# A change to a kernel

A Trainium2 kernel in raw Bass. Each change is traced through the code before it is run; then its result is given, and at the end why.

## The inputs

From the reference program:

~~~python
kernel_name = 'mk_metaformer_d1_conv_nchw128_r2_2fcd9e'
~~~

The reference program's inputs, by name, type and shape:

~~~text
x: float32 [4, 64, 32, 32]
L0_conv_offset_w: float32 [18, 64, 3, 3]
L0_conv_offset_b: float32 [18]
L0_conv_mask_w: float32 [9, 64, 3, 3]
L0_conv_mask_b: float32 [9]
L0_conv_weight: float32 [64, 64, 3, 3]
L0_conv_bn_gamma: float32 [64]
L0_conv_bn_beta: float32 [64]
L0_conv_bn_mean: float32 [64]
L0_conv_bn_var: float32 [64]
L0_ffn_sigma: float32 [16]
L0_ffn_phi: float32 [2048, 16]
L0_ffn_M_u: float32 [4, 3, 64, 64]
L0_ffn_M_phi_plus: float32 [4, 16, 64, 64]
L0_ffn_M_phi_minus: float32 [4, 16, 64, 64]
L0_ffn_log_weights: float32 [4]
L0_ffn_gumbel: float32 [4]
~~~

## The kernel

This version passes the check below. Parts that the changes do not touch are left out, as marked.

~~~python
import numpy as np
import concourse.bass as bass
from concourse import mybir
from contextlib import ExitStack
F32, F16, I32 = mybir.dt.float32, mybir.dt.float16, mybir.dt.int32
ALU, ACT, AX = mybir.AluOpType, mybir.ActivationFunctionType, mybir.AxisListType
P = 128
B, C, H, W = 4, 64, 32, 32
T = H * W
BP = B // 2
NJ = T // (2 * P)
NQ = BP * NJ
NR = 2 * NQ
BLK = 4
TAPS = 9
NOFF = 3 * TAPS
NCH = 32
ROW = 4 * C
SIDE = H + 1
PH, PW = H + 2, W + 2
K = 16
HALF = T // 2
BRANCHES = 4
HLEN = HALF + 2
HPAD = P + 2
HROW = HPAD + HALF + 2
START = 2
LN1_EPS, LN2_EPS, BN_EPS = 1e-6, 1e-5, 1e-5
U_SCALE = 32.0
PHI_SCALE = 256.0
# ... lines 31 to 36 stand in the diff
    with ctx:
        def sb(name, shape, dt=F32):
            return ctx.enter_context(nc.sbuf_tensor(name, shape, dt))
        def sem(name):
            return ctx.enter_context(nc.semaphore(name))
        def dram(name, shape, dt=F32):
            return nc.dram_tensor(name, shape, dt, kind="Internal").ap()
        def ap(a, offset, dims):
            return bass.AP(a.tensor, offset, dims)
# ... lines 46 to 54 stand in the diff
        ones = sb("ones", [K, P])
        off_bias = sb("off_bias", [P, NOFF])
        w_off_raw = sb("w_off_raw", [NOFF, C * TAPS])
        w_off_dup = sb("w_off_dup", [NOFF, TAPS, 2, C])
        w_off = sb("w_off", [P, TAPS, NCH])
        w_raw = sb("w_raw", [C, C * TAPS])
        w_scaled = sb("w_scaled", [C, TAPS * C])
        w_main = sb("w_main", [P, 5, C])
        bn_col = sb("bn_col", [C, 2])
        bn_row = sb("bn_row", [P, 4, C])
        x_both = sb("x_both", [P, 2 * BP * T])
        x_ch = x_both[:, 0:BP * T].rearrange("c (b t) -> c b t", b=BP)
        x_rev = x_both[:, BP * T:2 * BP * T].rearrange("c (b t) -> c b t", b=BP)
        x_tok = sb("x_tok", [P, NQ, 2, 2, C])
# ... lines 69 to 75 stand in the diff
        pos_i = sb("pos_i", [P, BLK, TAPS, 2], I32)
        corner = sb("corner", [P, BLK, TAPS, 2])
        frac = sb("frac", [P, BLK, TAPS, 2])
# ... lines 79 to 83 left out
        G = sb("G", [P, BLK, TAPS, ROW])
        V = sb("V", [P, 2, TAPS * C])
        n_store = sb("n_store", [P, NQ, 2, 2, C])
        vT = sb("vT", [P, 2, 5, P])
        expo = sb("expo", [P, 2, C])
        sil = sb("sil", [P, 2, C])
        cen = sb("cen", [P, 2, C])
        sq = sb("sq", [P, 2, C])
# ... lines 92 to 99 stand in the diff
        f_rows = sb("f_rows", [K, 2, 2, HROW], F16)
        f_diag = sb("f_diag", [K, K])
        sig = sb("sig", [P, 4, K])
        f_scale = sb("f_scale", [P, K])
        br = sb("br", [P, 10, BRANCHES])
        w_diag = sb("w_diag", [P, BRANCHES, 2, P])
        mu_raw = sb("mu_raw", [P, BRANCHES, 3 * C])
# ... lines 107 to 121 stand in the diff
            sem(n) for n in ("s_ident", "s_const", "s_woff", "s_w", "s_bn", "s_phi", "s_mats", "s_small"))
        zeroed, border_stored, padded_stored = sem("zeroed"), sem("border_stored"), [sem(f"padded_stored{i}") for i in range(BP)]
        table_stored = [sem(f"table_stored{i}") for i in range(BP)]
        x_reversed = sem("x_reversed")
        x_turned, x_copied, n_ready, n_turned, n_copied = (
            sem(n) for n in ("x_turned", "x_copied", "n_ready", "n_turned", "n_copied"))
        woff_ready, woff_turned, woff_copied = sem("woff_ready"), sem("woff_turned"), sem("woff_copied")
        w_ready, w_turned, w_copied = sem("w_ready"), sem("w_turned"), sem("w_copied")
        phi_turned, f_rows_ready, f_rows_stored = sem("phi_turned"), sem("f_rows_ready"), sem("f_rows_stored")
        diag_ready, f_scale_ready, f_scale_done = sem("diag_ready"), sem("f_scale_ready"), sem("f_scale_done")
        w_diag_ready, mats_summed = sem("w_diag_ready"), sem("mats_summed")
        mats_ready, mats_stored, mu_ready = sem("mats_ready"), sem("mats_stored"), sem("mu_ready")
        off_done, off_laid, off_turned, off_copied, mask_exp = (
            sem(n) for n in ("off_done", "off_laid", "off_turned", "off_copied", "mask_exp"))
        br_ready, br_exp = sem("br_ready"), sem("br_exp")
        idx_ready = sem("idx_ready")
        gathered = [sem(f"gathered{i}") for i in range(BLK)]
        v_ready = [sem(f"v_ready{i}") for i in range(2)]
        val_copied, y_done, y_exp, y_used, u_ready = (
            sem(n) for n in ("val_copied", "y_done", "y_exp", "y_used", "u_ready"))
        val_turned = sem("val_turned")
        u_turned, u_copied = sem("u_turned"), sem("u_copied")
        filt_loaded = [sem(f"filt_loaded{i}") for i in range(NSLOT)]
# ... lines 145 to 152 stand in the diff
        block = ctx.enter_context(nc.Block())
        @block.sync
        def _(sp):
            sp.dma_start(ident_swap[:], ident_in).then_inc(s_ident, 16)
            for bp in range(BP):
                sp.dma_start(x_ch[:, bp, :], ap(x, bp * 2 * C * T, [[T, P], [1, T]])).then_inc(s_x[bp], 16)
# ... lines 159 to 178 left out
            for bp in range(BP):
                sp.wait_ge(n_ready, bp + 1)
                for j in range(NJ):
                    for b2 in range(2):
                        b = 2 * bp + b2
                        dst = ap(padded, ((b * PH + 1 + H - 8 * (j + 1)) * PW + 1) * C, [[edge, 8], [2 * C, 16], [1, 2 * C]])
                        sp.dma_start(dst, n_store[:, 4 * bp + j, b2, :, :]).then_inc(padded_stored[bp], 16)
                sp.wait_ge(padded_stored[bp], 16 * 2 * NJ)
                for b in (2 * bp, 2 * bp + 1):
                    for cy in range(2):
# ... lines 189 to 217 stand in the diff
            pool.memset(zeros[:], 0.0).then_inc(zeroed, 1)
            pool.memset(n_pad[:], 0.0)
            pool.memset(w_off[:], 0.0).then_inc(zeroed, 1)
            pool.memset(uT[:, :, :, 0:1], 0.0).then_inc(zeroed, 1)
# ... lines 222 to 236 left out
        def _(dve):
# ... lines 238 to 242 left out
            def rsqrt(y, v, t):
                link(dve.tensor_scalar(t.bitcast(I32), v.bitcast(I32), 1, None, ALU.logical_shift_right))
                link(dve.tensor_scalar(y.bitcast(I32), t.bitcast(I32), -1.0, RSQRT_SEED, ALU.mult, ALU.add))
                for _ in range(3):
                    link(dve.scalar_tensor_tensor(t, y, -0.5, y, ALU.mult, ALU.mult))
                    link(dve.tensor_tensor(t, t, v, ALU.mult))
                    link(dve.scalar_tensor_tensor(y, t, 1.5, y, ALU.add, ALU.mult))
# ... lines 250 to 264 left out
            for bp in range(BP):
# ... lines 266 to 278 left out
                for p in range(2):
                    last = dve.tensor_copy(n_store[:, qs, :, 1 - p, :], n_tok[:, qs, p])
                last.then_inc(n_ready, 1)
            def offsets(bp):
# ... lines 283 to 289 stand in the diff
                m = mask[:, 4 * bp:4 * bp + 4].rearrange("s q k t -> s (q k t)")
                dve.wait_ge(mask_exp, bp + 1)
                link(dve.tensor_scalar(m, m, 1.0, None, ALU.add))
                link(dve.reciprocal(m, m))
            def positions(q, slot):
# ... lines 295 to 310 left out
                for cy in range(2):
                    dve.tensor_tensor(wts[:, slot, :, :, 2 * cy], my[:, cy], anti[:, :, :, 1], ALU.mult)
                    last = dve.tensor_tensor(wts[:, slot, :, :, 2 * cy + 1], my[:, cy], frac[:, :, :, 1], ALU.mult)
# ... lines 314 to 316 left out
            link(dve.tensor_reduce(br[:, 3, 0:1], br[:, 2, :], AX.X, ALU.max))
            dve.tensor_scalar(br[:, 4, :], br[:, 2, :], br[:, 3, 0:1], None, ALU.subtract).then_inc(br_ready, 1)
            for r in range(BRANCHES):
# ... lines 320 to 325 stand in the diff
            link(dve.tensor_reduce(br[:, 3, 3:4], br[:, 6, :], AX.X, ALU.max))
            link(dve.scalar_tensor_tensor(br[:, 7, :], br[:, 6, :], br[:, 3, 3:4], br[:, 8, :], ALU.is_ge, ALU.mult))
            link(dve.tensor_reduce(br[:, 3, 0:1], br[:, 7, :], AX.X, ALU.max))
# ... lines 329 to 331 left out
            for r in range(BRANCHES):
                for sign in range(2):
                    last = dve.tensor_scalar(w_diag[:, r, sign, :], ident, br[:, 9, r:r + 1], 1.0 - 2.0 * sign, ALU.mult, ALU.mult)
# ... lines 335 to 342 left out
            for par in range(2):
                row = f_rows[:, par, :, HPAD:HPAD + HALF]
                link(dve.tensor_scalar(row[:, 0, :], bank[par][0:K, :], f_max[:, 1:2], None, ALU.mult))
                last = dve.scalar_tensor_tensor(row[:, 1, :], bank[par][0:K, :], f_max[:, 1:2], row[:, 0, :], ALU.mult, ALU.subtract)
# ... lines 347 to 370 stand in the diff
            dve.scalar_tensor_tensor(f_scale[:], bank[4][:, 0:K], 1.0 / U_SCALE, sig[:, 3, :], ALU.mult, ALU.mult
                                     ).then_inc(f_scale_done, 1)
            offsets(1)
            masks(1)
            def weigh(q, slot, p, b2):
# ... lines 376 to 381 left out
                if b2 == 0:
                    dve.wait_ge(val_turned, START + 2 * q + p)
                dve.tensor_tensor(V[:, b2].rearrange("s (t c) -> s t c", c=C), G[:, k, :, 0:C], G[:, k, :, C:2 * C], ALU.add
                                  ).then_inc(v_ready[b2], 1)
            def finish(q, p):
# ... lines 387 to 394 stand in the diff
                dve.tensor_tensor(sil[:], y_ps.rearrange("s (b c) -> s b c", b=2), sil[:], ALU.mult).then_inc(y_used, 1)
                dve.wait_ge(y_used, START + r + 1)
                link(dve.tensor_tensor(x2, xs, sil[:], ALU.add))
                dve.sem_inc(dve_marks, 1)
                link(dve.tensor_reduce(st2[:, 0, :], x2, AX.X, ALU.add))
                link(dve.tensor_scalar(st2[:, 1, :], st2[:, 0, :], 1.0 / C, None, ALU.mult))
                link(dve.tensor_tensor(cen[:], x2, st2[:, 1, :].unsqueeze(2).broadcast_to([P, 2, C]), ALU.subtract))
                link(dve.tensor_tensor(sq[:], cen[:], cen[:], ALU.mult))
                link(dve.tensor_reduce(st2[:, 2, :], sq[:], AX.X, ALU.add))
# ... lines 404 to 413 stand in the diff
                for p in range(2):
                    weigh(q, slot, p, 0)
# ... lines 416 to 420 left out
                def link(ins, i=i, at0=at0):
                    steps[0] += 1
                    ins.then_inc(dve_step, 1)
                    dve.wait_ge(dve_step, steps[0] + per_loop * i)
# ... lines 425 to 432 left out
        def _(act):
# ... lines 434 to 438 left out
            for s in (u_copied, *conv_copied):
                act.sem_inc(s, START)
            for g in range(4):
                bp, jj = divmod(g, 2)
                act.wait_ge(x_turned, g + 1)
                act.copy(x_tok[:, 4 * bp + 2 * jj:4 * bp + 2 * jj + 2].rearrange("s q p b c -> s (q p b c)"),
                         bank[g][:]).then_inc(x_copied, 1)
# ... lines 446 to 462 stand in the diff
                    for p in range(2):
                        last = act.copy(n_pad[:, bp, 17 - 16 * jj:33 - 16 * jj, 2 - p:2 - p + W - 1:2],
                                        bank[2 * bp + jj][:, 256 * p:256 * p + 256].rearrange("c (y x) -> c y x", x=16))
                    last.then_inc(n_copied, 1)
            def lay_out_offsets(bp):
# ... lines 468 to 484 stand in the diff
            act.copy(w_main[0:C, 4, :], bank[6][0:C, 4 * C:5 * C]).then_inc(w_copied, 1)
            exp_masks(1)
# ... lines 487 to 493 stand in the diff
                act.wait_ge(val_turned, START + r + 1)
                for b2 in range(2):
                    act.copy(vT[:, b2, 0:4, :], val_ps[b2][:].rearrange("k (m s) -> k m s", m=4))
                act.copy(vT[0:C, :, 4, :], tail_ps[0:C, 0:256].rearrange("k (b s) -> k b s", b=2)).then_inc(val_copied, 1)
            def exp_y(r):
                act.wait_ge(y_done, r + 1)
                act.wait_ge(y_used, START + r)
                act.activation(expo[:], y_ps.rearrange("s (b c) -> s b c", b=2), ACT.Exp, scale=-1.0).then_inc(y_exp, 1)
            def copy_tokens(q, i):
                act.wait_ge(u_turned, START + 2 * q + i + 1)
                act.copy(uT[:, bass.ds(i, 1), q // NJ, 1 + P * (q % NJ):1 + P * (q % NJ) + P].rearrange("c o a -> c (o a)"),
                         val_ps[0][:, 0:P]).then_inc(u_copied, 1)
            act.wait_ge(f_scale_done, 1)
            with act.Fori(0, 2) as i:
# ... lines 508 to 539 stand in the diff
            for s in (val_turned, u_turned, *filt_used):
                pe.sem_inc(s, START)
            pe.wait_ge(s_ident, 16)
            for g in range(4):
                bp, jj = divmod(g, 2)
                if jj == 0:
                    pe.wait_ge(x_reversed, bp + 1)
                for j2 in range(2):
                    for p in range(2):
                        t = T - 255 - 256 * (2 * jj + j2) - p
                        last = pe.transpose(bank[g][:, P * (2 * j2 + p):P * (2 * j2 + p) + P], x_rev[:, bp, t:t + 255:2], ident)
                last.then_inc(x_turned, 1)
            pe.wait_ge(woff_ready, 1)
            for t in range(TAPS):
# ... lines 554 to 559 stand in the diff
                for jj in range(2):
                    for j2 in range(2):
                        for p in range(2):
                            last = pe.transpose(bank[2 * bp + jj][:, 256 * p + P * (1 - j2):256 * p + P * (1 - j2) + P],
                                                n_tok[:, 4 * bp + 2 * jj + j2, p].rearrange("s b c -> s (b c)"), ident)
                    last.then_inc(n_turned, 1)
            def convolve_offsets(bp):
# ... lines 567 to 582 stand in the diff
                if bp:
                    pe.wait_ge(off_copied, bp)
                for b2 in range(2):
                    for j2 in range(2):
# ... lines 587 to 604 stand in the diff
            pe.wait_ge(w_ready, 2)
            for m in range(5):
# ... lines 607 to 612 stand in the diff
            pe.wait_ge(s_mats, 16 * 6 * BRANCHES)
            for r in range(BRANCHES):
                for par in range(2):
                    if r:
                        pe.wait_ge(mats_ready, 2 * r - 1 + par)
# ... lines 618 to 625 left out
            def turn_values(r):
                for b2 in range(2):
                    pe.wait_ge(v_ready[b2], START + r + 1)
                pe.wait_ge(y_used, START + r)
                pe.wait_ge(u_copied, START + r)
                for b2 in range(2):
                    for m in range(4):
                        pe.transpose(val_ps[b2][:, P * m:P * m + P], V[:, b2, P * m:P * m + P], ident)
                    last = pe.transpose(tail_ps[0:C, P * b2:P * b2 + P], V[:, b2, 4 * P:4 * P + C], ident)
                last.then_inc(val_turned, 1)
            def convolve_values(r):
                pe.wait_ge(val_copied, r + 1)
                for b2 in range(2):
                    for m in range(5):
                        rows = min(P, (TAPS - 2 * m) * C + 1)
                        last = pe.matmul(y_ps[:, C * b2:C * b2 + C], vT[0:rows, b2, m, :], w_main[0:rows, m, :],
                                         start=(m == 0), stop=(m == 4))
                last.then_inc(y_done, 1)
            def turn_tokens(r):
                pe.wait_ge(u_ready, r + 1)
                pe.matmul(val_ps[0][:, 0:P], u_tok[:], swap, start=True, stop=True).then_inc(u_turned, 1)
            pe.wait_ge(w_copied, 1)
            pe.wait_ge(f_scale_done, 1)
            pe.wait_ge(zeroed, 3)
            with pe.Fori(0, 2) as i:
# ... lines 651 to 727 stand in the diff
_INS = ['x', 'L0_conv_offset_w', 'L0_conv_offset_b', 'L0_conv_mask_w', 'L0_conv_mask_b', 'L0_conv_weight',
        'L0_conv_bn_gamma', 'L0_conv_bn_beta', 'L0_conv_bn_mean', 'L0_conv_bn_var', 'L0_ffn_sigma', 'L0_ffn_phi',
        'L0_ffn_M_u', 'L0_ffn_M_phi_plus', 'L0_ffn_M_phi_minus', 'L0_ffn_log_weights', 'L0_ffn_gumbel']
def constants():
    s = P - 1 - np.arange(P)
    grid = np.zeros((P, 2 * NJ, NOFF), np.float32)
    for j in range(NJ):
        for p in range(2):
            for t in range(TAPS):
# ... lines 737 to 743 stand in the diff
    from concourse import mybir as _mybir
    from concourse.bass_utils import run_bass_kernel_spmd as _run
# ... lines 746 to 755 left out
~~~

## The check

Each version is built for the chip and then run in the instruction-level simulator with its race detector on. The run must end, and the outputs must be finite and agree with the reference within bounds. A version can fail by a data race, a semaphore race, a deadlock, NaN or inf, wrong values, a read of memory that it has not written, or a refusal by the build. The simulator fills memory that was never written with NaN and refuses most reads of bytes that still belong to an earlier tile. The race detector takes semaphore waits and drains, with what follows from them, as order. Queue order serves between TensorE's matmuls and transposes, except in the row-tile case below; on another engine it does not order a compute instruction's write after an earlier compute instruction's read, whatever the distance. It also counts as data races, when nothing orders them, two engines on one PSUM bank and 32-partition quadrant, reads included; two matmuls from different row tiles of one tiling mode into one bank and quadrant; and two Pool instructions in which different Q7 cores both read or both write the same 16 partitions, the cores being counted from each operand's start partition. A wait on an engine's compute instruction covers its earlier compute instructions. Most reads of SBUF or PSUM bytes last written under another tensor's name are refused, padding included.

## Change 1, to the kernel above

~~~diff
--- before.py
+++ after.py
@@ -31,6 +31,10 @@
 NSLOT = 4
 SEGS = [(0, HALF // 8), (HALF // 8, HALF // 4), (HALF // 4, HALF // 2), (HALF // 2, HALF)]
 RSQRT_SEED = float(0x5F3759DF)
+TAP_HALVES = (range(0, 5), range(5, 9))
+NCOL = P + 1
+WARM_UP = 6
+PASSES = [(n, tuple(range(n % NJ + 1))) for n in range(NQ - 1)] + [(NQ - 1, tuple(range(NJ - 1))), (NQ - 1, (NJ - 1,))]
 def metaformer_kernel(nc, x, offset_w, offset_b, mask_w, mask_b, weight, gamma, beta, mean, var,
                       sigma, phi, m_u, m_plus, m_minus, log_weights, gumbel, ident_in, grid_in, first_row_in, out):
     ctx = ExitStack()
@@ -46,9 +50,10 @@
         padded = dram("padded", [B, PH, PW, C])
         table = dram("corner_table", [B * SIDE * SIDE, ROW])
         hankel = dram("filter_rows", [K, 4, HROW], F16)
-        mix_d = dram("mix_matrices", [K, C, 4, 2, C])
-        ident_swap = sb("ident_swap", [P, 2, P])
+        mix_d = dram("mix_matrices", [K, C, 4, 3, C])
+        ident_swap = sb("ident_swap", [P, 3, P])
         ident, swap = ident_swap[:, 0, :], ident_swap[:, 1, :]
+        fold = ident_swap[:, 2, 0:C]
         grid = sb("grid", [P, 8, NOFF])
         first_row = sb("first_row", [P, NQ * BLK])
         zeros = sb("zeros", [P, PW * C // 16])
@@ -69,7 +74,7 @@
         n_tok = sb("n_tok", [P, NQ, 2, 2, C])
         n_pad = sb("n_pad", [P, BP, PH, PW])
         stat = sb("stat", [P, 6, 16])
-        off_ch = sb("off_ch", [2 * NCH, 2, 512])
+        off_ch = sb("off_ch", [P, 2, 512])
         offs = sb("offs", [P, NQ, BLK, NOFF])
         mask = sb("mask", [P, NQ, BLK, TAPS])
         pos = sb("pos", [P, BLK, TAPS, 2])
@@ -92,8 +97,8 @@
         st2 = sb("st2", [P, 6, 2])
         x2_tok = sb("x2_tok", [P, NR, 2, C])
         u_tok = sb("u_tok", [P, 2 * C])
-        u_hi = sb("u_hi", [P, NR, 2 * C], F16)
-        u_lo = sb("u_lo", [P, NR, 2 * C], F16)
+        u_hi = sb("u_hi", [P, NQ, 2, 2, C], F16)
+        u_lo = sb("u_lo", [P, NQ, 2, 2, C], F16)
         uT = sb("uT", [P, 2, BP, 1 + HALF])
         phi_sb = sb("phi_sb", [P, NJ, 2, K])
         f_max = sb("f_max", [K, 4])
@@ -107,15 +112,14 @@
         mu = sb("mu", [P, 4, 3, C])
         ring = sb("ring", [P, NSLOT * 2 * HLEN])
         ring_h = ring[:].bitcast(F16).rearrange("s (n p h c) -> s n p h c", n=NSLOT, p=2, h=2)
-        ring_m = sb("ring_m", [P, NSLOT, 2, 2, C])
+        ring_m = sb("ring_m", [P, NSLOT, 2 * 3 * C])
         u_conv = sb("u_conv", [P, 2, 2, 2, P])
-        o_raw = sb("o_raw", [P, 2, P])
-        o_sb = sb("o_sb", [C, 2, 2 * P])
+        o_sb = sb("o_sb", [P, 2, 2 * P])
         m_raw = ring[:, 0:BRANCHES * 2 * 8 * C].rearrange("d (r m k e) -> d r m k e", r=BRANCHES, m=2, k=8)
-        m_out = x_both[:].rearrange("d (k s p e) -> d k s p e", k=8, s=4, p=2)
+        m_out = x_both[:, 0:2 * 8 * 3 * C].rearrange("d (n k p e) -> d n k p e", n=2, k=8, p=3)
         bank = [ctx.enter_context(nc.psum_tensor(f"bank{i}", [P, 512], F32)) for i in range(8)]
         conv_ps, acc_ps = bank[0:2], bank[2:4]
-        val_ps, tail_ps, odd_ps = bank[4:6], bank[6], bank[7]
+        val_ps, tail_ps, off_ps = bank[4:6], bank[6], bank[7]
         y_ps = tail_ps[:, 256:256 + 2 * C]
         s_x = [sem(f"s_x{i}") for i in range(BP)]
         s_ident, s_const, s_woff, s_w, s_bn, s_phi, s_mats, s_small = (
@@ -145,8 +149,7 @@
         filt_used = [sem(f"filt_used{i}") for i in range(NSLOT)]
         conv_done = [sem(f"conv_done{i}") for i in range(2)]
         conv_copied = [sem(f"conv_copied{i}") for i in range(2)]
-        out_raw, odd_done, out_copied, out_stored = (
-            sem(n) for n in ("out_raw", "odd_done", "out_copied", "out_stored"))
+        out_copied, out_stored = sem("out_copied"), sem("out_stored")
         dve_step = sem("dve_step")
         pool_marks, pe_marks, dve_marks, act_marks = (sem(f"{n}_marks") for n in ("pool", "pe", "dve", "act"))
         N_SMALL = 3
@@ -189,29 +192,38 @@
                         sp.dma_start(ap(table, b * SIDE * SIDE * ROW + cy * 2 * C, [[SIDE * ROW, SIDE], [ROW, SIDE], [1, 2 * C]]),
                                      ap(padded, (b * PH + cy) * edge, [[edge, SIDE], [C, SIDE], [1, 2 * C]])
                                      ).then_inc(table_stored[bp], 16)
+            for i, m in enumerate((m_plus, m_minus)):
+                for kh in range(2):
+                    for r in range(BRANCHES):
+                        sp.dma_start(m_raw[C * kh:C * kh + C, r, i, :, :],
+                                      ap(m, (r * K + 8 * kh) * C * C, [[C, C], [C * C, 8], [1, C]])).then_inc(s_mats, 16)
+            for half in range(2):
+                for r in range(BRANCHES):
+                    sp.dma_start(mu_raw[C * half:C * half + C, r, :],
+                                  ap(m_u, r * 3 * C * C, [[C, C], [C * C, 3], [1, C]])).then_inc(s_mats, 16)
             sp.wait_ge(f_rows_ready, 1)
             sp.dma_start(ap(hankel, 0, [[4 * HROW, K], [1, 4 * HROW]]), f_rows[:].rearrange("k p h c -> k (p h c)")
                          ).then_inc(f_rows_stored, 16)
-            sp.wait_ge(mats_ready, 8)
-            for kh in range(2):
-                sp.dma_start(ap(mix_d, 8 * kh * C * 8 * C, [[8 * C, C], [C * 8 * C, 8], [1, 8 * C]]),
-                             m_out[C * kh:C * kh + C, :, :, :, :]).then_inc(mats_stored, 16)
+            for r in range(BRANCHES):
+                sp.wait_ge(mats_ready, 2 * (r + 1))
+                for kh in range(2):
+                    sp.dma_start(ap(mix_d, 8 * kh * C * 12 * C + (3 - r) * 3 * C, [[12 * C, C], [C * 12 * C, 8], [1, 3 * C]]),
+                                 m_out[C * kh:C * kh + C, r % 2].rearrange("d k p e -> d k (p e)")).then_inc(mats_stored, 16)
             sp.wait_ge(f_rows_stored, 16)
-            sp.wait_ge(mats_stored, 32)
-            for n in range(NQ):
-                j = n % NJ
-                ncol = 2 + P * (j + 1)
-                seg0, nseg = unit_ranges(j)
+            sp.wait_ge(mats_stored, 32 * BRANCHES)
+            for m, (n, j2s) in enumerate(PASSES):
+                ncol = 2 + P * (n % NJ - j2s[0] + 1)
+                seg0, nseg = unit_ranges(n % NJ)
                 with sp.Fori(0, 2) as i:
                     for kk in range(8):
                         slot = kk % NSLOT
-                        sp.wait_ge(filt_used[slot], START + 4 * n + 2 * i + kk // NSLOT)
+                        sp.wait_ge(filt_used[slot], START + 4 * m + 2 * i + kk // NSLOT)
                         k = 8 * i + kk
                         sp.dma_start(ring_h[:, slot].rearrange("s p h c -> s (p h) c")[:, :, 0:ncol],
                                      ap(hankel, k * 4 * HROW + HPAD - 2 - (P - 1), [[1, P], [HROW, 4], [1, ncol]])
                                      ).then_inc(filt_loaded[slot], 16)
-                        sp.dma_start(ring_m[:, slot, 0:nseg, :, :],
-                                     ap(mix_d, k * C * 8 * C + seg0 * 2 * C, [[0, 2], [8 * C, C], [1, nseg * 2 * C]])
+                        sp.dma_start(ring_m[:, slot, 0:(3 * nseg - 1) * C],
+                                     ap(mix_d, k * C * 12 * C + seg0 * 3 * C, [[C, 2], [12 * C, C], [1, (3 * nseg - 1) * C]])
                                      ).then_inc(filt_loaded[slot], 16)
         @block.gpsimd
         def _(pool):
@@ -283,7 +295,7 @@
                 dve.wait_ge(off_turned, bp + 1)
                 for b2 in range(2):
                     dst = offs[:, 4 * bp:4 * bp + 4, b2::2, :].rearrange("s (g j) p n -> s g (j p) n", g=2)
-                    src = odd_ps[:, 256 * b2:256 * b2 + 256].rearrange("s (m g n) -> s g m n", m=4, g=2)
+                    src = off_ps[:, 256 * b2:256 * b2 + 256].rearrange("s (m g n) -> s g m n", m=4, g=2)
                     last = dve.tensor_tensor(dst, grid[:].rearrange("s (g m) n -> s g m n", g=2), src[:, :, :, 0:NOFF], ALU.subtract)
                 last.then_inc(off_copied, 1)
             def masks(bp):
@@ -320,6 +332,24 @@
                 dve.memset(br[:, 8, r:r + 1], float(BRANCHES - r))
             rsqrt(sig[:, 1, :], sig[:, 0, :], sig[:, 2, :])
             link(dve.tensor_tensor(sig[:, 1, :], sig[:, 1, :], sig[:, 0, :], ALU.mult))
+            offsets(0)
+            masks(0)
+            positions(0, 0)
+            dve.wait_ge(s_w, 16)
+            dve.wait_ge(s_bn, 16 * 6)
+            bn = bn_row[C:C + 1]
+            tmp = expo[C:C + 1]
+            link(dve.tensor_scalar(bn_col[:, 1:2], bn_col[:, 1:2], BN_EPS, None, ALU.add))
+            rsqrt(st2[0:C, 0, 0:1], bn_col[:, 1:2], st2[0:C, 1, 0:1])
+            link(dve.tensor_tensor(bn_col[:, 0:1], bn_col[:, 0:1], st2[0:C, 0, 0:1], ALU.mult))
+            dve.tensor_scalar(w_scaled[:].rearrange("o (t c) -> o t c", t=TAPS),
+                              w_raw[:].rearrange("o (c t) -> o t c", t=TAPS), bn_col[:, 0:1], None, ALU.mult
+                              ).then_inc(w_ready, 1)
+            link(dve.tensor_scalar(bn[:, 3, :], bn[:, 3, :], BN_EPS, None, ALU.add))
+            rsqrt(tmp[:, 0, :], bn[:, 3, :], tmp[:, 1, :])
+            link(dve.tensor_tensor(bn[:, 0, :], bn[:, 0, :], tmp[:, 0, :], ALU.mult))
+            link(dve.tensor_tensor(bn[:, 2, :], bn[:, 2, :], bn[:, 0, :], ALU.mult))
+            dve.tensor_tensor(w_main[C:C + 1, 4, :], bn[:, 1, :], bn[:, 2, :], ALU.subtract).then_inc(w_ready, 1)
             dve.wait_ge(br_exp, 1)
             link(dve.reciprocal(br[:, 3, 2:3], br[:, 3, 1:2]))
             link(dve.tensor_scalar(br[:, 6, :], br[:, 5, :], br[:, 3, 2:3], None, ALU.mult))
@@ -347,24 +377,6 @@
             last.then_inc(f_rows_ready, 1)
             link(dve.reciprocal(f_max[:, 2:3], f_max[:, 1:2]))
             dve.tensor_scalar(f_diag[:], ident[0:K, 0:K], f_max[:, 2:3], None, ALU.mult).then_inc(diag_ready, 1)
-            offsets(0)
-            masks(0)
-            positions(0, 0)
-            dve.wait_ge(s_w, 16)
-            dve.wait_ge(s_bn, 16 * 6)
-            bn = bn_row[C:C + 1]
-            tmp = expo[C:C + 1]
-            link(dve.tensor_scalar(bn_col[:, 1:2], bn_col[:, 1:2], BN_EPS, None, ALU.add))
-            rsqrt(st2[0:C, 0, 0:1], bn_col[:, 1:2], st2[0:C, 1, 0:1])
-            link(dve.tensor_tensor(bn_col[:, 0:1], bn_col[:, 0:1], st2[0:C, 0, 0:1], ALU.mult))
-            dve.tensor_scalar(w_scaled[:].rearrange("o (t c) -> o t c", t=TAPS),
-                              w_raw[:].rearrange("o (c t) -> o t c", t=TAPS), bn_col[:, 0:1], None, ALU.mult
-                              ).then_inc(w_ready, 1)
-            link(dve.tensor_scalar(bn[:, 3, :], bn[:, 3, :], BN_EPS, None, ALU.add))
-            rsqrt(tmp[:, 0, :], bn[:, 3, :], tmp[:, 1, :])
-            link(dve.tensor_tensor(bn[:, 0, :], bn[:, 0, :], tmp[:, 0, :], ALU.mult))
-            link(dve.tensor_tensor(bn[:, 2, :], bn[:, 2, :], bn[:, 0, :], ALU.mult))
-            dve.tensor_tensor(w_main[C:C + 1, 4, :], bn[:, 1, :], bn[:, 2, :], ALU.subtract).then_inc(w_ready, 1)
             rsqrt(sig[:, 3, :], sig[:, 1, :], sig[:, 2, :])
             link(dve.tensor_tensor(sig[:, 3, :], sig[:, 3, :], sig[:, 1, :], ALU.mult))
             dve.wait_ge(f_scale_ready, 1)
@@ -387,8 +399,9 @@
                 r = 2 * q + p
                 xs = x_tok[:, bass.ds(q, 1), p].rearrange("s o b c -> s (o b) c")
                 x2 = x2_tok[:, bass.ds(r, 1)].rearrange("s o b c -> s (o b) c")
-                hi = u_hi[:, bass.ds(r, 1)].rearrange("s o c -> s (o c)")
-                lo = u_lo[:, bass.ds(r, 1)].rearrange("s o c -> s (o c)")
+                hi = u_hi[:, bass.ds(q, 1), :, p].rearrange("s o b c -> s (o b) c")
+                lo = u_lo[:, bass.ds(q, 1), :, p].rearrange("s o b c -> s (o b) c")
+                u = u_tok[:].rearrange("s (b c) -> s b c", b=2)
                 dve.wait_ge(y_exp, r + 1)
                 link(dve.tensor_scalar(expo[:], expo[:], 1.0, None, ALU.add))
                 link(dve.reciprocal(sil[:], expo[:]))
@@ -404,10 +417,10 @@
                 link(dve.tensor_scalar(st2[:, 3, :], st2[:, 2, :], 1.0 / C, LN2_EPS, ALU.mult, ALU.add))
                 rsqrt(st2[:, 4, :], st2[:, 3, :], st2[:, 5, :])
                 dve.wait_ge(u_turned, START + r)
-                link(dve.tensor_tensor(u_tok[:].rearrange("s (b c) -> s b c", b=2), cen[:],
+                link(dve.tensor_tensor(u, cen[:],
                                        st2[:, 4, :].unsqueeze(2).broadcast_to([P, 2, C]), ALU.mult))
-                link(dve.tensor_scalar(hi, u_tok[:], U_SCALE, None, ALU.mult))
-                dve.scalar_tensor_tensor(lo, u_tok[:], U_SCALE, hi, ALU.mult, ALU.subtract).then_inc(u_ready, 1)
+                link(dve.tensor_scalar(hi, u, U_SCALE, None, ALU.mult))
+                dve.scalar_tensor_tensor(lo, u, U_SCALE, hi, ALU.mult, ALU.subtract).then_inc(u_ready, 1)
             def step(q, slot, last=False):
                 if not last:
                     positions(q + 1, 1 - slot)
@@ -446,17 +459,6 @@
             act.wait_ge(woff_turned, 1)
             act.wait_ge(zeroed, 2)
             act.copy(w_off[:, :, 0:NOFF], bank[6][:, 0:TAPS * NOFF].rearrange("c (t n) -> c t n", t=TAPS)).then_inc(woff_copied, 1)
-            for i, m in enumerate((m_plus, m_minus)):
-                for kh in range(2):
-                    for r in range(BRANCHES):
-                        act.dma_start(m_raw[C * kh:C * kh + C, r, i, :, :],
-                                      ap(m, (r * K + 8 * kh) * C * C, [[C, C], [C * C, 8], [1, C]])).then_inc(s_mats, 16)
-            for half in range(2):
-                for r in range(BRANCHES):
-                    act.dma_start(mu_raw[C * half:C * half + C, r, :],
-                                  ap(m_u, r * 3 * C * C, [[C, C], [C * C, 3], [1, C]])).then_inc(s_mats, 16)
-            act.wait_ge(br_ready, 1)
-            act.activation(br[:, 5, :], br[:, 4, :], ACT.Exp, accum_out=br[:, 3, 1:2]).then_inc(br_exp, 1)
             def lay_out_normalised(bp):
                 for jj in range(2):
                     act.wait_ge(n_turned, 2 * bp + jj + 1)
@@ -468,17 +470,19 @@
                 act.wait_ge(off_done, bp + 1)
                 if bp:
                     act.wait_ge(off_turned, bp)
-                act.copy(off_ch[:, 0, :], val_ps[0][0:2 * NCH, :])
-                act.copy(off_ch[:, 1, :], val_ps[1][0:2 * NCH, :]).then_inc(off_laid, 1)
+                act.copy(off_ch[:, 0, :], val_ps[0][:])
+                act.copy(off_ch[:, 1, :], val_ps[1][:]).then_inc(off_laid, 1)
             def exp_masks(bp):
                 act.wait_ge(off_copied, bp + 1)
                 qs = slice(4 * bp, 4 * bp + 4)
                 act.activation(mask[:, qs].rearrange("s q k t -> s (q k) t"),
                                offs[:, qs].rearrange("s q k n -> s (q k) n")[:, :, 2 * TAPS:NOFF], ACT.Exp).then_inc(mask_exp, 1)
             lay_out_normalised(0)
+            act.wait_ge(br_ready, 1)
+            act.activation(br[:, 5, :], br[:, 4, :], ACT.Exp, accum_out=br[:, 3, 1:2]).then_inc(br_exp, 1)
             lay_out_offsets(0)
+            exp_masks(0)
             lay_out_normalised(1)
-            exp_masks(0)
             lay_out_offsets(1)
             act.wait_ge(w_turned, 1)
             act.copy(w_main[:, 0:4, :], bank[6][:, 0:4 * C].rearrange("k (t o) -> k t o", t=4))
@@ -487,7 +491,12 @@
             for r in range(BRANCHES):
                 for par in range(2):
                     act.wait_ge(mats_summed, 3 * r + par + 1)
-                    act.copy(m_out[:, :, 3 - r, par, :], bank[par][:].rearrange("d (k e) -> d k e", k=8)).then_inc(mats_ready, 1)
+                    if par == 0 and r >= 2:
+                        act.wait_ge(mats_stored, 32 * (r - 1))
+                    sums = bank[par][:].rearrange("d (k e) -> d k e", k=8)
+                    if par == 0:
+                        act.copy(m_out[:, r % 2, :, 2, :], sums)
+                    act.copy(m_out[:, r % 2, :, par, :], sums).then_inc(mats_ready, 1)
                 act.wait_ge(mats_summed, 3 * r + 3)
                 act.copy(mu[:, 3 - r].rearrange("d i e -> d (i e)"), bank[2][:, 0:3 * C]).then_inc(mu_ready, 1)
             def copy_values(r):
@@ -508,32 +517,38 @@
                 copy_values(i)
                 exp_y(i)
                 copy_tokens(0, i)
-            for n in range(NQ):
-                with act.Fori(0, 2) as i:
-                    actions = {}
-                    if n + 1 < NQ:
-                        actions = {VALUES_AT: lambda: copy_values(2 * n + 2 + i), Y_AT: lambda: exp_y(2 * n + 2 + i),
-                                   TOKENS_AT: lambda: copy_tokens(n + 1, i)}
+            def copy_products(m, kk, i):
+                for b2 in range(2):
+                    act.wait_ge(conv_done[b2], 16 * m + 8 * i + kk + 1)
+                    act.sem_inc(act_marks, 1)
+                    for src in range(2):
+                        half = slice(C * src, C * src + C)
+                        c = conv_ps[b2][half, :]
+                        first, stride = ((1, NCOL), (NCOL, 1 - NCOL))[src]
+                        c = bass.AP(c.tensor, c.offset + first, [c.ap[0], [stride, 2], [1, P]])
+                        last = act.activation(u_conv[half, kk % 2, b2], c, ACT.Copy, scale=f_scale[half, bass.ds(8 * i + kk, 1)])
+                    last.then_inc(conv_copied[b2], 1)
+            for m, (n, j2s) in enumerate(PASSES):
+                def half_pass(i):
+                    r = hosted(m, i)
                     for kk in range(8):
-                        act.wait_ge(conv_done[kk % 2], 8 * n + 4 * i + kk // 2 + 1)
-                        act.sem_inc(act_marks, 1)
-                        act.activation(u_conv[:, kk % 2].rearrange("c t p a -> c (t p a)"), conv_ps[kk % 2][:], ACT.Copy,
-                                       scale=f_scale[:, bass.ds(8 * i + kk, 1)]).then_inc(conv_copied[kk % 2], 1)
-                        if kk in actions:
-                            actions[kk]()
-                act.wait_ge(filt_used[NSLOT - 1], START + 4 * (n + 1))
-                act.copy(o_raw[:, 0, :], acc_ps[0][:, 0:P])
-                act.copy(o_raw[:, 1, :], acc_ps[1][:, 0:P]).then_inc(out_raw, 1)
-                if n:
-                    act.wait_ge(out_stored, 16 * n)
-                o = o_sb[:].rearrange("e b (a p) -> e b a p", p=2)
-                act.wait_ge(out_raw, n + 1)
-                act.copy(o[:, :, :, 0], o_raw[0:C])
-                act.wait_ge(odd_done, n + 1)
-                act.copy(o[:, :, :, 1], odd_ps[0:C, 0:2 * P].rearrange("e (b a) -> e b a", b=2)).then_inc(out_copied, 1)
-                act.wait_ge(out_copied, n + 1)
-                act.dma_start(ap(out, (n // NJ) * 2 * C * T + 2 * P * (n % NJ), [[T, C], [C * T, 2], [1, 2 * P]]),
-                              o_sb[:]).then_inc(out_stored, 16)
+                        copy_products(m, kk, i)
+                        if r is not None and kk == VALUES_AT:
+                            copy_values(r)
+                        if r is not None and kk == Y_AT:
+                            exp_y(r)
+                        if r is not None and kk == TOKENS_AT:
+                            copy_tokens(n + 1 if m < NQ - 2 else NQ - 1, r % 2 if isinstance(r, int) else i)
+                run_halves(act, m, half_pass)
+                if j2s[-1] == n % NJ:
+                    act.wait_ge(filt_used[NSLOT - 1], START + 4 * (m + 1))
+                    if n >= 2:
+                        act.wait_ge(out_stored, 16 * (n - 1))
+                    act.copy(o_sb[:, n % 2, :].rearrange("e (a p) -> e p a", p=2),
+                             acc_ps[n % 2][:, 0:2 * P].rearrange("e (p a) -> e p a", p=2)).then_inc(out_copied, 1)
+                    act.wait_ge(out_copied, n + 1)
+                    act.dma_start(ap(out, (n // NJ) * 2 * C * T + 2 * P * (n % NJ), [[T, P], [1, 2 * P]]),
+                                  o_sb[:, n % 2, :]).then_inc(out_stored, 16)
             act.wait_ge(out_stored, 16 * NQ)
         @block.tensor
         def _(pe):
@@ -554,6 +569,8 @@
                 last = pe.transpose(bank[6][:, NOFF * t:NOFF * t + NOFF], w_off_dup[:, t].rearrange("o h c -> o (h c)"),
                                     ident[0:NOFF, 0:NOFF])
             last.then_inc(woff_turned, 1)
+            for _ in range(WARM_UP):
+                pe.matmul(off_ps[:], ident, x_ch[:, 0, 0:512], start=True, stop=True)
             def turn_normalised(bp):
                 pe.wait_ge(n_ready, bp + 1)
                 pe.wait_ge(x_copied, 2 * (bp + 1))
@@ -567,16 +584,22 @@
                 if bp:
                     pe.wait_ge(off_laid, bp)
                 pe.wait_ge(n_copied, 2 * (bp + 1))
-                for t in range(TAPS):
-                    dy, dx = divmod(t, 3)
-                    for jj in range(2):
-                        for b2 in range(2):
-                            half = slice(C * b2, C * b2 + C)
-                            y0, x0 = 18 - 16 * jj - dy, 2 - dx
-                            a = n_pad[half, bp, y0:y0 + 16, x0:x0 + W - 1:2]
-                            a = bass.AP(a.tensor, a.offset, [a.ap[0], [1, 2], *a.ap[1:]])
-                            last = pe.matmul(val_ps[b2][NCH * jj:NCH * jj + NCH, :], w_off[half, t, :], a,
-                                             start=(t == 0), stop=(t == TAPS - 1))
+                pe.wait_ge(woff_copied, 1)
+                for t in range(len(TAP_HALVES[0])):
+                    for b2 in range(2):
+                        for tg in range(2):
+                            if t == len(TAP_HALVES[tg]):
+                                continue
+                            tap = TAP_HALVES[tg][t]
+                            dy, dx = divmod(tap, 3)
+                            for jj in range(2):
+                                half = slice(C * b2, C * b2 + C)
+                                y0, x0 = 18 - 16 * jj - dy, 2 - dx
+                                a = n_pad[half, bp, y0:y0 + 16, x0:x0 + W - 1:2]
+                                a = bass.AP(a.tensor, a.offset, [a.ap[0], [1, 2], *a.ap[1:]])
+                                group = NCH * (2 * tg + jj)
+                                last = pe.matmul(val_ps[b2][group:group + NCH, :], w_off[half, tap, :], a,
+                                                 start=(t == 0), stop=(tap == TAP_HALVES[tg][-1]))
                 last.then_inc(off_done, 1)
             def turn_offsets(bp):
                 pe.wait_ge(off_laid, bp + 1)
@@ -587,18 +610,11 @@
                         for p in range(2):
                             col = 64 * (4 * b2 + 2 * j2 + p)
                             src = 256 * (1 - p) + P * (1 - j2)
-                            last = pe.transpose(odd_ps[:, col:col + 64], off_ch[:, b2, src:src + P], ident[0:64, 0:64])
+                            last = pe.matmul(off_ps[:, col:col + 64], off_ch[:, b2, src:src + P], fold, start=True, stop=True)
                 last.then_inc(off_turned, 1)
             turn_normalised(0)
-            pe.wait_ge(woff_copied, 1)
             convolve_offsets(0)
             turn_offsets(0)
-            pe.wait_ge(s_phi, 16)
-            pe.wait_ge(n_copied, 2)
-            for par in range(2):
-                for j in range(NJ):
-                    last = pe.transpose(bank[par][0:K, P * j:P * j + P], phi_sb[:, j, par, :], ident)
-            last.then_inc(phi_turned, 1)
             turn_normalised(1)
             convolve_offsets(1)
             turn_offsets(1)
@@ -607,6 +623,11 @@
                 rows = min(P, (TAPS - 2 * m) * C)
                 last = pe.transpose(bank[6][0:rows, C * m:C * m + C], w_scaled[:, P * m:P * m + rows], ident[0:C, 0:C])
             last.then_inc(w_turned, 1)
+            pe.wait_ge(s_phi, 16)
+            for par in range(2):
+                for j in range(NJ):
+                    last = pe.transpose(bank[par][0:K, P * j:P * j + P], phi_sb[:, j, par, :], ident)
+            last.then_inc(phi_turned, 1)
             pe.wait_ge(diag_ready, 1)
             pe.matmul(val_ps[0][:, 0:K], ones[:], f_diag[:], start=True, stop=True).then_inc(f_scale_ready, 1)
             pe.wait_ge(w_diag_ready, 1)
@@ -651,77 +672,83 @@
                 turn_values(i)
                 convolve_values(i)
                 turn_tokens(i)
-            for n in range(NQ):
+            for m, (n, j2s) in enumerate(PASSES):
                 bp, j = divmod(n, NJ)
                 seg0, nseg = unit_ranges(j)
+                acc = acc_ps[n % 2]
+                opens, closes = j2s[0] == 0, j2s[-1] == j
                 ranges = [(s, max(SEGS[s][0], P * j) - P * j, min(SEGS[s][1], P * j + P) - P * j)
                           for s in range(seg0, seg0 + nseg)]
                 def convolve(kk, i):
                     slot = kk % NSLOT
-                    pe.wait_ge(filt_loaded[slot], 32 * (4 * n + 2 * i + kk // NSLOT + 1))
-                    pe.wait_ge(conv_copied[kk % 2], START + 8 * n + 4 * i + kk // 2)
-                    for src in range(2):
-                        dst = conv_ps[kk % 2][:, P * src:P * src + P]
-                        dst = bass.AP(dst.tensor, dst.offset, [dst.ap[0], [P * (3 - 2 * src), 2], [1, P]])
-                        for j2 in range(j + 1):
-                            c0 = 2 + P * (j - j2)
+                    pe.wait_ge(filt_loaded[slot], 32 * (4 * m + 2 * i + kk // NSLOT + 1))
+                    for b2 in range(2):
+                        pe.wait_ge(conv_copied[b2], START + 16 * m + 8 * i + kk)
+                        for j2 in j2s:
+                            c0 = 1 + P * (j - j2)
                             for e, (u, part) in enumerate(((u_hi, 0), (u_hi, 1), (u_lo, 0))):
-                                h = ring_h[:, slot, 0, part, c0:c0 + P]
-                                h = bass.AP(h.tensor, h.offset, [h.ap[0], [2 * HLEN - src, 2], [1, P]])
-                                last = pe.matmul(dst, u[:, 2 * (NJ * bp + j2) + src, :], h,
-                                                 start=(j2 == 0 and e == 0), stop=(j2 == j and e == 2))
-                    last.then_inc(conv_done[kk % 2], 1)
+                                h = ring_h[:, slot, :, part, c0:c0 + NCOL]
+                                last = pe.matmul(conv_ps[b2][:, 0:2 * NCOL].rearrange("c (t a) -> c t a", t=2),
+                                                 u[:, NJ * bp + j2, b2].rearrange("s p c -> s (p c)"), h,
+                                                 start=(j2 == j2s[0] and e == 0), stop=(j2 == j2s[-1] and e == 2))
+                        last.then_inc(conv_done[b2], 1)
                 def mix(kk, i):
                     slot = kk % NSLOT
-                    pe.wait_ge(conv_copied[kk % 2], START + 8 * n + 4 * i + kk // 2 + 1)
+                    for b2 in range(2):
+                        pe.wait_ge(conv_copied[b2], START + 16 * m + 8 * i + kk + 1)
                     pe.sem_inc(pe_marks, 1)
-                    for par in range(2):
-                        for s, a0, a1 in ranges:
-                            for p in range(2):
-                                for b2 in range(2):
-                                    half = slice(C * b2, C * b2 + C)
-                                    last = pe.matmul(acc_ps[b2][C * p:C * p + C, a0:a1], ring_m[half, slot, s - seg0, par, :],
-                                                     u_conv[half, kk % 2, par, p, a0:a1], start=False, stop=False,
-                                                     skip_group_check=True)
-                    last.then_inc(filt_used[slot], 1)
-                if n:
-                    pe.wait_ge(out_raw, n)
-                    if n >= 2:
-                        pe.wait_ge(out_copied, n - 1)
-                    pe.matmul(odd_ps[0:C, 0:2 * P], ident[:, C:P], o_raw[:].rearrange("e b a -> e (b a)"),
-                              start=True, stop=True).then_inc(odd_done, 1)
-                pe.wait_ge(u_copied, START + 2 * n + 2)
-                for p in range(2):
-                    for b2 in range(2):
-                        pe.matmul(acc_ps[b2][C * p:C * p + C, 0:P], x2_tok[:, 2 * n + p, b2, :], swap,
-                                  start=True, stop=False, skip_group_check=True)
-                for lag in range(3):
+                    start = not closes and kk == 0 and isinstance(i, int) and i == 0
                     for s, a0, a1 in ranges:
                         for p in range(2):
-                            src, shift = (p - lag) % 2, (p - lag) // 2
-                            a = 1 + P * j + shift
+                            for b2 in range(2):
+                                first = ((s - seg0) * 3 + p) * C
+                                last = pe.matmul(acc[C * b2:C * b2 + C, P * p + a0:P * p + a1], ring_m[:, slot, first:first + C],
+                                                 u_conv[:, kk % 2, b2, p, a0:a1], start=start, stop=False,
+                                                 skip_group_check=True)
+                    last.then_inc(filt_used[slot], 1)
+                if opens and n >= 2:
+                    pe.wait_ge(out_copied, n - 1)
+                if closes:
+                    pe.wait_ge(u_copied, START + 2 * n + 2)
+                    for p in range(2):
+                        pe.matmul(acc[:, P * p:P * p + P], x2_tok[:, 2 * n + p].rearrange("s b c -> s (b c)"), swap,
+                                  start=opens, stop=False, skip_group_check=True)
+                    for lag in range(3):
+                        (src, shift), (src1, shift1) = [((p - lag) % 2, (p - lag) // 2) for p in range(2)]
+                        for s, a0, a1 in ranges:
                             for b2 in range(2):
                                 half = slice(C * b2, C * b2 + C)
-                                pe.matmul(acc_ps[b2][C * p:C * p + C, a0:a1], mu[half, s, lag, :],
-                                          uT[half, src, bp, a + a0:a + a1], start=False, stop=False, skip_group_check=True)
-                with pe.Fori(0, 2) as i:
-                    actions = {}
-                    if n + 1 < NQ:
-                        actions = {VALUES_AT: lambda: turn_values(2 * n + 2 + i), Y_AT: lambda: convolve_values(2 * n + 2 + i),
-                                   TOKENS_AT: lambda: turn_tokens(2 * n + 2 + i)}
+                                u = uT[half, src, bp, 1 + P * j + shift + a0:1 + P * j + shift + a1]
+                                u = bass.AP(u.tensor, u.offset, [u.ap[0], [(src1 - src) * BP * (1 + HALF) + shift1 - shift, 2], u.ap[-1]])
+                                pe.matmul(acc[half, 0:2 * P].rearrange("e (p a) -> e p a", p=2)[:, :, a0:a1], mu[half, s, lag, :], u,
+                                          start=False, stop=False, skip_group_check=True)
+                def half_pass(i):
+                    r = hosted(m, i)
                     for kk in range(8):
                         convolve(kk, i)
                         if kk:
                             mix(kk - 1, i)
-                        if kk in actions:
-                            actions[kk]()
+                        if r is not None and kk == VALUES_AT:
+                            turn_values(r)
+                        if r is not None and kk == Y_AT:
+                            convolve_values(r)
+                        if r is not None and kk == TOKENS_AT:
+                            turn_tokens(r)
                     mix(7, i)
-            pe.wait_ge(out_raw, NQ)
-            pe.wait_ge(out_copied, NQ - 1)
-            pe.matmul(odd_ps[0:C, 0:2 * P], ident[:, C:P], o_raw[:].rearrange("e b a -> e (b a)"),
-                      start=True, stop=True).then_inc(odd_done, 1)
+                run_halves(pe, m, half_pass)
 LINKS_PER_STEP = 61
 VALUES_AT, Y_AT, TOKENS_AT = 1, 3, 7
+def hosted(m, i):
+    if m < NQ - 2:
+        return 2 * m + 2 + i
+    return {(NQ - 2, 1): NR - 2, (NQ - 1, 0): NR - 1}.get((m, i))
+def run_halves(engine, m, body):
+    if m < NQ - 2:
+        with engine.Fori(0, 2) as i:
+            body(i)
+    else:
+        for i in range(2):
+            body(i)
 def unit_ranges(j):
     hit = [s for s, (a, b) in enumerate(SEGS) if a < P * (j + 1) and b > P * j]
     return hit[0], len(hit)
@@ -737,7 +764,7 @@
                 grid[:, 2 * j + p, 2 * t] = H + 1 - (8 * j + s // 16 + t // 3)
                 grid[:, 2 * j + p, 2 * t + 1] = W + 1 - (2 * (s % 16) + p + t % 3)
     first = np.array([(2 * (q // NJ) + k % 2) * SIDE * SIDE for q in range(NQ) for k in range(BLK)], np.float32)
-    return {"ident": np.stack([np.eye(P), np.eye(P)[::-1]], 1).astype(np.float32), "grid": grid, "first_row": np.tile(first, (P, 1))}
+    return {"ident": np.stack([np.eye(P), np.eye(P)[::-1], np.tile(np.eye(C), (2, 2))], 1).astype(np.float32), "grid": grid, "first_row": np.tile(first, (P, 1))}
 def kernel(**inputs):
     import numpy as _np
     import concourse.bacc as _bacc
~~~

### Trace

1. The diff, in order.
   - Constants: TAP_HALVES, NCOL=129, WARM_UP=6, and PASSES, with NQ=8, NJ=4 and nine passes.
   - mix_d gets three blocks. ident_swap gets a fold plane. off_ch widens to 128 partitions, and u_hi/u_lo are re-laid.
   - ring_m becomes 384 columns per slot. o_raw goes and o_sb gets two halves. m_out becomes two slots in x_both.
   - odd_ps becomes off_ps (bank7). out_raw and odd_done go.
   - SP: m_raw and mu_raw loads arrive here. There are four rounds of mix_d stores on mats_stored, then a filter loop over PASSES.
   - DVE: offsets(0), masks(0), positions(0,0) and the bn work move before br_exp. hi/lo views change.
   - ACT: the order changes; m_out gets a third block and a slot wait. There are new copy_products, and output copies into o_sb[:, n % 2].
   - PE: warm-up matmuls, four-group offset convolution, fold matmuls, phi turned later, one accumulator bank per n, combined mix.
   - constants() adds the fold plane.

2. Do the warm-up matmuls read x_ch before it lands? They follow `pe.wait_ge(x_reversed, bp + 1)` for both bp. x_rev is made from x_ch, so its producer needs the load first, though its lines are left out. They write bank7, next written by PE itself in turn_offsets. ACT later overwrites x_both through m_out, but only after mats_summed, which PE signals after the warm-up.

3. Can the new order deadlock?
   - DVE offsets(0) needs off_turned 1. That needs off_laid 1 from ACT, and ACT's lay_out_offsets(0) sits behind br_ready, which DVE gives before offsets(0).
   - masks(0) needs mask_exp 1. ACT's exp_masks(0) needs only off_copied 1.
   - PE's w_ready 2 comes from DVE before diag_ready, and the phi transposes come before PE waits diag_ready.
   - ACT's exp_masks(1) needs off_copied 2, which DVE gives after f_scale_done. That needs PE but no further ACT work.
   No cycle is seen.

4. Bank reuse: phi transposes write banks 0 and 1. Their last reader was ACT's lay_out_normalised(0), covered by n_copied 2 in convolve_offsets(0). The bank 4 matmul for f_scale follows off_laid 2 in turn_offsets(1). Both close.

5. Offset convolution: groups sit at partitions 0, 32, 64 and 96. tg=0 uses taps 0-4 and tg=1 taps 5-8, so t=4 skips tg=1. Each group is its own quadrant, so each start clears only its own bits. All four quadrants of both banks are written before off_ch reads them. For a given b2 every group uses the same row half, and val_ps[b2] separates the row tiles by bank. fold sums partitions k and k+64, which adds the tap halves.

6. s_mats: 2·2·4 + 2·4 = 24 DMAs, and the wait is 16·6·4 = 384 = 24·16. The count agrees.

7. m_out slots. ACT, for r=2 and par=0, waits `act.wait_ge(mats_stored, 32 * (r - 1))`, that is 32, then overwrites slot 0. SP issues two stores for r at mats_ready 2(r+1), each adding 16.
   - Trip r=0: mats_ready 2, SP issues S0a and S0b.
   - Trip r=1: ACT writes slot 1 with no store wait, mats_ready reaches 4, and SP issues S1a and S1b with only `sp.wait_ge(mats_ready, 4)` before them.
   Is something making S0 finish before S1 begins? No SP line waits on mats_stored until the full 128. So when ACT stands at 32, all four stores may be in flight and up to 64 increments can arrive.
   The Trainium skill's DMA page says completion is not FIFO per issuing engine, and that two DMAs in flight on one semaphore can fill each other's count. S1's increments can therefore meet the wait of 32 while S0a still reads slot 0. At r=3 the wait of 64 likewise has the r=2 stores possibly outstanding, because those are issued once ACT reaches mats_ready 6. This is a wait that different increments can meet. The earlier code waited once for the full 32, with nothing else able to count.

8. The output has the same form. At n=2 ACT waits out_stored 16 with stores 0 and 1 both issued and no wait between them. At n=7 it waits 96 with seven stores issued. Store 1 can meet store 0's share. The old wait 16·n covered every issued store. This comes later in the run than step 7.

9. ring_m: the load covers (3·nseg−1)·C columns. The largest read is ((nseg−1)·3+1)·C + C, the same end. The source end is seg0·3C + C + (3·nseg−1)·C ≤ 12C. Each segment of `mix_d` holds M0,M1,M0; half 0 starts at its first block and half 1 starts one block later, which matches the swapped parity written into u_conv. That closes.

10. conv_ps: PE waits conv_copied START+16m+8i+kk, the count after every previous kk, so the bank is free. u_conv slot kk%2 is overwritten after conv_done of kk, which PE issues after mix(kk−2). The ACT reads reach columns 1..128 and 129..256 of the 258 written. filt_used gains four per slot per pass, matching 4·m.

11. Accumulator starts. For n=0, `pe.matmul(acc[:, P * p:P * p + P], ..., start=opens` runs with p=0 on columns 0-127, then p=1 on columns 128-255 of one bank, both over all quadrants. Does the second start hurt the first? The Trainium skill's PSUM page says first_mm clears the written bits of the whole 2 KiB bank on the quadrants written. So the bits of columns 0-127 are cleared, and the following mu matmuls with start=False overwrite x2 there on first touch instead of adding. The even half of the output would lose its residual. mix with start=True in pass 7 repeats this across p and across segments, losing products of kk=0. This shows only in the final comparison.

12. Weighing. Two kinds of fault stand.
    - The partial waits on mats_stored (step 7) and out_stored (step 8) can be met by increments from different in-flight DMAs. The first is reached in the setup phase, before the main loop.
    - The repeated starts in one bank (step 11) give wrong values, seen only at the end.
    A detector that checks semaphore waits should stop at mats_stored first. If it treats stores of one queue as ordered, the wrong values remain. The forecast is a semaphore race.

Verdict before the run: it fails with a semaphore race (chance of passing: 13 in 100).

### Result

The version failed with a semaphore race.

~~~text
SemaphoreRace: Activation (I-3750) waits for semaphore $137 mats_stored >= 32, which can be met by SP (I-132) (incremented it to 16), SP (I-133) (incremented it to 32) and also by SP (I-135) (incremented it to 48), SP (I-136) (incremented it to 64): on hardware the wait may pass after either.
~~~

## Trying a fix

Step 7 found it: Activation's wait for 32 at r=2 should count SP I-132 and I-133, but round 1's I-135 and I-136 share `mats_stored`. Each `m_out` slot needs its own count; step 8's `out_stored` likewise. Step 11's repeated starts also need one clear per bank.

~~~diff
--- before.py
+++ after.py
@@ -135,5 +135,5 @@
         diag_ready, f_scale_ready, f_scale_done = sem("diag_ready"), sem("f_scale_ready"), sem("f_scale_done")
         w_diag_ready, mats_summed = sem("w_diag_ready"), sem("mats_summed")
-        mats_ready, mats_stored, mu_ready = sem("mats_ready"), sem("mats_stored"), sem("mu_ready")
+        mats_ready, mats_stored, mu_ready = sem("mats_ready"), [sem(f"mats_stored{i}") for i in range(2)], sem("mu_ready")
         off_done, off_laid, off_turned, off_copied, mask_exp = (
             sem(n) for n in ("off_done", "off_laid", "off_turned", "off_copied", "mask_exp"))
@@ -150,5 +150,5 @@
         conv_done = [sem(f"conv_done{i}") for i in range(2)]
         conv_copied = [sem(f"conv_copied{i}") for i in range(2)]
-        out_copied, out_stored = sem("out_copied"), sem("out_stored")
+        out_copied, out_stored = sem("out_copied"), [sem(f"out_stored{i}") for i in range(2)]
         dve_step = sem("dve_step")
         pool_marks, pe_marks, dve_marks, act_marks = (sem(f"{n}_marks") for n in ("pool", "pe", "dve", "act"))
@@ -209,7 +209,8 @@
                 for kh in range(2):
                     sp.dma_start(ap(mix_d, 8 * kh * C * 12 * C + (3 - r) * 3 * C, [[12 * C, C], [C * 12 * C, 8], [1, 3 * C]]),
-                                 m_out[C * kh:C * kh + C, r % 2].rearrange("d k p e -> d k (p e)")).then_inc(mats_stored, 16)
+                                 m_out[C * kh:C * kh + C, r % 2].rearrange("d k p e -> d k (p e)")).then_inc(mats_stored[r % 2], 16)
             sp.wait_ge(f_rows_stored, 16)
-            sp.wait_ge(mats_stored, 32 * BRANCHES)
+            for s in mats_stored:
+                sp.wait_ge(s, 16 * BRANCHES)
             for m, (n, j2s) in enumerate(PASSES):
                 ncol = 2 + P * (n % NJ - j2s[0] + 1)
@@ -493,5 +494,5 @@
                     act.wait_ge(mats_summed, 3 * r + par + 1)
                     if par == 0 and r >= 2:
-                        act.wait_ge(mats_stored, 32 * (r - 1))
+                        act.wait_ge(mats_stored[r % 2], 32 * (r // 2))
                     sums = bank[par][:].rearrange("d (k e) -> d k e", k=8)
                     if par == 0:
@@ -544,11 +545,12 @@
                     act.wait_ge(filt_used[NSLOT - 1], START + 4 * (m + 1))
                     if n >= 2:
-                        act.wait_ge(out_stored, 16 * (n - 1))
+                        act.wait_ge(out_stored[n % 2], 16 * (n // 2))
                     act.copy(o_sb[:, n % 2, :].rearrange("e (a p) -> e p a", p=2),
                              acc_ps[n % 2][:, 0:2 * P].rearrange("e (p a) -> e p a", p=2)).then_inc(out_copied, 1)
                     act.wait_ge(out_copied, n + 1)
                     act.dma_start(ap(out, (n // NJ) * 2 * C * T + 2 * P * (n % NJ), [[T, P], [1, 2 * P]]),
-                                  o_sb[:, n % 2, :]).then_inc(out_stored, 16)
-            act.wait_ge(out_stored, 16 * NQ)
+                                  o_sb[:, n % 2, :]).then_inc(out_stored[n % 2], 16)
+            for s in out_stored:
+                act.wait_ge(s, 16 * (NQ // 2))
         @block.tensor
         def _(pe):
@@ -698,5 +700,4 @@
                         pe.wait_ge(conv_copied[b2], START + 16 * m + 8 * i + kk + 1)
                     pe.sem_inc(pe_marks, 1)
-                    start = not closes and kk == 0 and isinstance(i, int) and i == 0
                     for s, a0, a1 in ranges:
                         for p in range(2):
@@ -704,14 +705,17 @@
                                 first = ((s - seg0) * 3 + p) * C
                                 last = pe.matmul(acc[C * b2:C * b2 + C, P * p + a0:P * p + a1], ring_m[:, slot, first:first + C],
-                                                 u_conv[:, kk % 2, b2, p, a0:a1], start=start, stop=False,
+                                                 u_conv[:, kk % 2, b2, p, a0:a1], start=False, stop=False,
                                                  skip_group_check=True)
                     last.then_inc(filt_used[slot], 1)
                 if opens and n >= 2:
                     pe.wait_ge(out_copied, n - 1)
+                if opens:
+                    pe.matmul(acc[:, 0:2 * P].rearrange("e (p a) -> e p a", p=2), zeros[:, 0:P], ident_swap[:, 0:2, :],
+                              start=True, stop=False, skip_group_check=True)
                 if closes:
                     pe.wait_ge(u_copied, START + 2 * n + 2)
                     for p in range(2):
                         pe.matmul(acc[:, P * p:P * p + P], x2_tok[:, 2 * n + p].rearrange("s b c -> s (b c)"), swap,
-                                  start=opens, stop=False, skip_group_check=True)
+                                  start=False, stop=False, skip_group_check=True)
                     for lag in range(3):
                         (src, shift), (src1, shift1) = [((p - lag) % 2, (p - lag) // 2) for p in range(2)]
~~~

Each slot's next store follows the wait that frees it, so no foreign increment can count: `mats_stored` ends at 64 per slot and `out_stored` at 64 per half. One zero matmul opens all 256 columns in every quadrant, after which every write adds. `zeros` has 136 columns and is covered by `zeroed` 3. The risks are a left-out use of either semaphore, or a further fault in the large change. Chance of passing: 77 in 100.

The patched version passed the check.

The run confirms the patched version; it was not run on a chip. One semaphore per slot cures the wait for `mats_stored`, and `out_stored` is mended alike. Both double buffers keep their overlap. The one clear per bank, which adds a zero matmul for each output unit, follows the PSUM rule, but no run tested that hunk or the `out_stored` hunk alone.

## Why change 1 failed

The deciding rule is in the message, and the Trainium skill's DMA page agrees: completion is not FIFO per issuing engine, so two DMAs in flight on one semaphore can fill each other's count. Before the change `m_out` had no reused slot, and each wait on `mats_stored` or `out_stored` asked for everything issued on it so far.

By that page a chip would be exposed too: ACT could overwrite `m_out` under a store and put wrong matrices in `mix_d` (not run).

The trace in hindsight. The forecast was right. Step 7 decided it, with the very wait, the value 32 and the total of 64.

Step 10 is false in "columns 1..128 and 129..256": with `((1, NCOL), (NCOL, 1 - NCOL))`, src 0 reads 1..128 and 130..257, and src 1 reads 129..256 and 1..128. All lie within the 258 written.

Step 11 is false in "and across segments": at n=7 `unit_ranges` gives one segment, (256, 512). Its repeated start across p stands by the PSUM rule. The patched version has one start for each output unit, on a zero matmul over all 256 columns; the loss itself was not run.

Step 8's fault is also gone there. Step 2 rested partly on left-out lines. The result settles the doubt in step 12 about stores of one queue.

To carry over. When a buffer becomes double-buffered, check each wait on its DMA semaphore: if a DMA of the other slot can be in flight on that semaphore before this slot's DMA has finished, a partial count does not show that this slot's DMA finished.
